# A change to a kernel

A Trainium2 kernel in raw Bass. Each change is traced through the code before it is run; then its result is given, and at the end why.

## The inputs

From the reference program:

~~~python
kernel_name = 'mk_adaln_ffn_d1_seqx_r2_2e9d1d'
~~~

The reference program's inputs, by name, type and shape:

~~~text
x: float32 [8, 512, 2048]
itok_B_0_23: int32 [8]
L0_cond_W: float32 [2048, 2048]
L0_cond_b: float32 [2048]
L0_cond_lora_As: float32 [32, 2048, 16]
L0_cond_lora_Bs: float32 [32, 16, 2048]
L0_ffn_route_w: float32 [8, 2048]
L0_ffn_A: float32 [8, 16, 2048]
L0_ffn_Bw: float32 [8, 2048, 16]
~~~

## The kernel

This version passes the check below. Lines that stand in the diff are not repeated here, as marked.

~~~python
from contextlib import ExitStack
import concourse.bass as bass
from concourse import mybir
ALU = mybir.AluOpType
ACT = mybir.ActivationFunctionType
AX_X = mybir.AxisListType.X
F32 = mybir.dt.float32
F32R = mybir.dt.float32r
I32 = mybir.dt.int32
P = 128
GROUP = 32
NGROUPS = P // GROUP
def adaln_ffn(nc, xT, slot_of, W, PT, bias, loraA, loraB, BwT, outT):
    NB, NQ, _, PC, T = xT.shape
    C = NQ * PC
    NP2 = C // 2
    NWB, NWH, _, WO, WI = W.shape
    E = 8
    R = 16
    ER = E * R
# ... lines 21 to 29 stand in the diff
    SRING = 4
    NWP = NWB * NWH
    PT_PARTS = [(0, 2), (2, 4), (4, 8), (8, 12), (12, 16)]
    NPT = len(PT_PARTS)
    OPEN = NWB // 2
    ORDER = [(blk, part) for part in range(NWH) for blk in range(OPEN)] + [
        (blk, part) for blk in range(OPEN, NWB) for part in range(NWH)]
    DONE = [max(n for n in range(NWP) if ORDER[n][0] == blk) + 1 for blk in range(NWB)]
    NPIECES = NB * NQ
    assert ER == P and WI == 2 * P and NWB == NP2 and NB * R == P and BIAS_ROW < GROUP
    ctx = ExitStack()
    with ctx:
        def sb(name, shape, dt=F32, scope=ctx):
            return scope.enter_context(nc.sbuf_tensor(name, shape, dt))
        def psum(name, shape):
            return ctx.enter_context(nc.psum_tensor(name, shape, F32))
        def sem(name):
            return ctx.enter_context(nc.semaphore(name))
        phase1 = ExitStack()
        w_ring = sb("w_ring", [P, WRING, WO, WI], F32, phase1)
        phase1.close()
        x_hi = sb("x_hi", [P, SRING, 2, T], F32R)
        x_lo = sb("x_lo", [P, SRING, 2, T], F32R)
        assert WRING == 2 * SRING and WO * WI == 2 * T
# ... lines 54 to 78 stand in the diff
        m_lo = sb("m_lo", [P, C, ER], F32R)
        ext = [sb(f"ext{i}", [P, C, GROUP]) for i in range(2)]
        la = sb("la", [P, NB, C, R])
# ... lines 82 to 107 stand in the diff
        d_w = [sem(f"d_w{i}") for i in range(WRING)]
# ... lines 109 to 122 stand in the diff
        def x_landed(eng, k):
            eng.wait_ge(d_x[k % XRING], 16 * (k // XRING + 1))
        def x_pair(u, j):
# ... lines 126 to 138 stand in the diff
            if blk == 3:
                return [(bank_r, 6, 1), (bank_l, 7, 1)]
            return [(bank_out[blk % 2], 2 * blk, 2)]
        M_LOTS = [sum(len(w_banks(b)) for b in range(blk + 1)) for blk in range(NWB)]
        def out_banks(u, j):
            nt = UNITS[u][2]
            if nt == T:
                return bank_out[j % 2][:, :, :]
            return bank_out[j // 2 % 2][:, j % 2, :].rearrange("p (i t) -> p i t", i=2)
        def pairs_added(u, j):
            if UNITS[u][2] == T:
                return NP2 * u + j - 1
            if UNITS[u - 1][2] == T and j < 4:
                return NP2 * u - 1 + j // 2
            return NP2 * u + j - 3
        block = ctx.enter_context(nc.Block())
        @block.sync
        def _(sp):
            def load_w(n):
                if n >= WRING:
                    sp.wait_ge(t_w, n - WRING + 1)
                blk, part = ORDER[n]
                if n == 0:
                    sp.dma_start(w_ring[:, 0, 0:WO // 2, :], W[blk, part, :, 0:WO // 2, :]).then_inc(d_w_first, 16)
                    sp.dma_start(w_ring[:, 0, WO // 2:WO, :], W[blk, part, :, WO // 2:WO, :]).then_inc(d_w[0], 16)
                else:
                    sp.dma_start(w_ring[:, n % WRING, :, :], W[blk, part]).then_inc(d_w[n % WRING], 16)
            def load_x(k):
                slot = k % XRING
# ... lines 168 to 174 stand in the diff
                sp.wait_ge(v_out, (k + 1) * (PC // 2))
                sp.dma_start(outT[k // NQ, k % NQ], x_ring[:, k % XRING, :, :]).then_inc(d_out[k % XRING], 16)
            for n in range(NWP):
                load_w(n)
                if n in (1, 3, 5):
                    k = 2 + n // 2
                    c0, c1 = PT_PARTS[k]
                    sp.dma_start(pt[:, c0:c1, :], PT[:, c0:c1, :]).then_inc(d_pt[k], 16)
                if n == 7:
                    sp.dma_start(bias_sb[:, :], bias).then_inc(d_bias, 16)
                if n == BW_AT:
                    sp.dma_start(bw_raw, BwT).then_inc(d_bw, 16)
                if n >= NWP - 4 * NQ and n % 4 == 3:
                    load_x((n - NWP + 4 * NQ) // 4)
            for k in range(NQ, XRING):
                load_x(k)
            LAG = 2
            LAST = NPIECES - NQ
            for k in range(LAST):
                store(k)
                if k >= LAG and k - LAG + XRING < NPIECES:
                    load_x(k - LAG + XRING)
            for u in range(NB - 1, NU):
                b, t0, nt = UNITS[u]
                for j in range(NP2):
                    sp.wait_ge(v_out, NP2 * u + j + 1)
                    q, c = 2 * j // PC, 2 * j % PC
                    sp.dma_start(outT[b, q, :, c:c + 2, t0:t0 + nt], x_pair(u, j)).then_inc(d_last, 16)
            for s in range(XRING):
                sp.wait_ge(d_out[s], 16 * len(range(s, LAST, XRING)))
# ... lines 205 to 230 stand in the diff
                if u == 2:
                    pool.wait_ge(d_la, 16 * (NB - 2))
# ... lines 233 to 254 stand in the diff
                c0, c1 = PT_PARTS[k]
                act.dma_start(pt[:, c0:c1, :], PT[:, c0:c1, :]).then_inc(d_pt[k], 16)
            act.dma_start(slots[:, :], slot_of).then_inc(d_slots, 16)
            act.wait_ge(d_slots, 16)
            slot = [act.value_load(slots[0:1, b:b + 1], min_val=0, max_val=NSLOTS - 1) for b in range(NB)]
            def load_a(b0, b1):
                for b in range(b0, b1):
                    act.dma_start(la[:, b, :, :].rearrange("p c r -> p (c r)"),
                                  loraA[bass.ds(slot[b], 1), :, :].rearrange("s p n -> p (s n)")).then_inc(
                                      d_la0 if b < 2 else d_la, 16)
            def copy(out, in_, done):
                act.activation(out, in_, ACT.Copy).then_inc(done, 1)
            def m_block(n):
                act.wait_ge(t_w, DONE[n])
                for bank, c, k in w_banks(n):
                    sums = bank[:, :, 0:PN] if k == 2 else bank[:, 0:PN].unsqueeze(1)
                    copy(m_hi[:, c:c + k, :], sums[:, :, E:PN], a_m)
# ... lines 272 to 292 stand in the diff
                m_block(n)
            def split_hi(u, j):
                b, _, nt = UNITS[u]
                g = NP2 * u + j
                if u == 0 and j < SRING:
                    act.wait_ge(t_w, NWP - WRING + j + 1)
                elif g >= SRING:
                    act.wait_ge(t_main, g - SRING + 1)
                x_landed(act, NQ * b + 2 * j // PC)
                copy(x_hi[:, g % SRING, :, 0:nt], x_pair(u, j), a_xhi)
            for j in range(SRING):
# ... lines 304 to 336 stand in the diff
                dve.tensor_tensor(out, a, b, ALU.subtract).then_inc(done, 1)
            def m_block(n):
                for i, (bank, c, k) in enumerate(w_banks(n)):
                    sums = bank[:, :, 0:PN] if k == 2 else bank[:, 0:PN].unsqueeze(1)
                    dve.wait_ge(a_m, 3 * (M_LOTS[n] - len(w_banks(n)) + i + 1))
                    sub(m_lo[:, c:c + k, :], sums[:, :, E:PN], m_hi[:, c:c + k, :], v_m)
            dve.memset(warm[:, :], 0.0).then_inc(v_warm, 1)
            dve.wait_ge(d_bias, 16)
            for c in range(C):
                for k in range(NPT):
                    if c == PT_PARTS[k][0]:
                        dve.wait_ge(d_pt[k], 16)
                if c == 0:
                    dve.tensor_scalar(pb_sum[0][:, :], pt[:, 0, :], bias_sb[:, 0:1], None, ALU.mult).then_inc(v_pb, 1)
                else:
                    dve.wait_ge(v_pb, c)
# ... lines 353 to 371 stand in the diff
                m_block(n)
            def split_lo(u, j):
                nt = UNITS[u][2]
                g = NP2 * u + j
                if u == 0 and j < SRING:
                    dve.wait_ge(t_w, NWP - SRING + j + 1)
                elif g >= SRING:
# ... lines 379 to 430 stand in the diff
                dve.tensor_tensor(x, out_banks(u, j), x, ALU.add).then_inc(v_out, 1)
            dve.wait_ge(g_const, CONSTS)
            for j in range(SRING):
# ... lines 434 to 449 stand in the diff
                weigh_lo(u)
                if u >= 1:
                    for j in range(NP2 - HELD[u] + 1, NP2):
                        add_x(u - 1, j)
            for j in range(NP2):
                add_x(NU - 1, j)
        @block.tensor
        def _(pe):
            mm = pe.matmul
            def w_piece(n):
                blk, part = ORDER[n]
                if part == 0 and blk >= OPEN:
                    pe.wait_ge(v_m, M_LOTS[blk - OPEN if blk < OPEN + 2 else blk - 2])
                halves = ((0, WO // 2), (WO // 2, WO)) if n == 0 else ((0, WO),)
                for o0, o1 in halves:
                    if o1 == WO:
                        pe.wait_ge(d_w[n % WRING], 16 * (n // WRING + 1))
                    else:
                        pe.wait_ge(d_w_first, 16)
                    for i in range(2):
                        bank = w_banks(blk)[i][0][:, 0:PN] if len(w_banks(blk)) == 2 else w_banks(blk)[0][0][:, i, 0:PN]
                        for o in range(o0, o1):
                            k = part * WO + o
                            for p in range(NPT):
                                if blk == 0 and i == 0 and k == PT_PARTS[p][0]:
                                    pe.wait_ge(d_pt[p], 16)
                            last = mm(bank, w_ring[:, n % WRING, o, i * P:(i + 1) * P],
                                      pt[:, k, :], start=(k == 0), stop=(k == C - 1))
                last.then_inc(t_w, 1)
            pe.wait_ge(v_warm, 1)
            for _ in range(WARM_UP):
                mm(bank_h[:, :], warm[:, 0:P], warm[:, :], start=True, stop=True)
            for n in range(BP_AT):
                w_piece(n)
            pe.wait_ge(g_lb, 1)
            pe.wait_ge(v_m, M_LOTS[OPEN - 1])
            for c in range(C):
                last = mm(bank_l[:, 0:PN], lb_cols[:, c, :, :].rearrange("p b r -> p (b r)"), pt[:, c, :],
                          start=(c == 0), stop=(c == C - 1))
# ... lines 489 to 505 stand in the diff
                if u == 0 and j < 2:
                    pe.wait_ge(v_m, M_LOTS[-1])
                else:
                    pe.wait_ge(v_out, pairs_added(u, j))
                if u == 0 and j == 0:
                    pe.wait_ge(v_bw, 1)
                if j == 0:
                    pe.wait_ge(v_whlo, u + 1)
                hi, lo = wh_hi[u % 2][:, 0:nt], wh_lo[u % 2][:, 0:nt]
                for i in range(2):
                    o = slice((2 * j + i) * P, (2 * j + i + 1) * P)
                    out = out_banks(u, j)[:, i, :]
                    mm(out, bw_hi[:, o], hi, start=True, stop=False)
                    mm(out, bw_hi[:, o], lo, start=False, stop=False)
# ... lines 520 to 529 stand in the diff
                        if c % PC == 0:
                            x_landed(pe, NQ * b + c // PC)
                        if u == 0 and c % 2 == 0:
                            pe.wait_ge(a_m, 3 * M_LOTS[c // 2])
                        last = mm(bank_e[g * GROUP:(g + 1) * GROUP, 0:nt], ext[u % 2][:, c, :], x_pair(u, c // 2)[:, c % 2, :],
# ... lines 535 to 541 stand in the diff
                for j in range(NP2):
                    g = NP2 * u + j
                    pe.wait_ge(v_xlo, g + 1)
                    for i in range(2):
                        c = 2 * j + i
                        hi, lo = x_hi[:, g % SRING, i, 0:nt], x_lo[:, g % SRING, i, 0:nt]
                        mm(h, m_hi[:, c, :], hi, start=(c == 0), stop=False)
                        mm(h, m_hi[:, c, :], lo, start=False, stop=False)
                        last = mm(h, m_lo[:, c, :], hi, start=False, stop=(c == C - 1))
                    last.then_inc(t_main, 1)
                    if j == LOG_AT:
# ... lines 553 to 569 stand in the diff
            for j in range(NP2):
                out_pair(NU - 1, j)
def kernel(x, itok_B_0_23, L0_cond_W, L0_cond_b, L0_cond_lora_As, L0_cond_lora_Bs, L0_ffn_route_w, L0_ffn_A, L0_ffn_Bw):
    import numpy as np
    import concourse.bacc as bacc
    from concourse.bass_utils import run_bass_kernel_spmd
    x, slot_of, W, bias, loraA, loraB, route_w, A, Bw = (np.asarray(a) for a in (
        x, itok_B_0_23, L0_cond_W, L0_cond_b, L0_cond_lora_As, L0_cond_lora_Bs, L0_ffn_route_w, L0_ffn_A, L0_ffn_Bw))
    nb, t, d = x.shape
    dout, din = W.shape
    nslots, _, r = loraA.shape
    e = route_w.shape[0]
    c, pc, wblock, wo = d // P, 4, 2 * P, 4
    arrays = {
        "xT": x.reshape(nb, t, c // pc, pc, P).transpose(0, 2, 4, 3, 1),
        "slot_of": slot_of.reshape(1, nb),
        "W": W.reshape(dout // (wo * P), wo, P, din // wblock, wblock).transpose(3, 0, 2, 1, 4),
        "PT": np.concatenate([route_w, A.reshape(e * r, dout)]).reshape(e * r + e, dout // P, P).transpose(2, 1, 0),
        "bias": bias.reshape(dout // P, P).T,
        "loraA": loraA.reshape(nslots, c, P, r).transpose(0, 2, 1, 3).reshape(nslots, P, c * r),
        "loraB": loraB.reshape(nslots, r, dout // P, P).transpose(0, 3, 2, 1).reshape(nslots, P, dout // P * r),
        "BwT": Bw.transpose(0, 2, 1).reshape(e * r, dout),
    }
    arrays = {name: np.ascontiguousarray(a) for name, a in arrays.items()}
    nc = bacc.Bacc("TRN2", target_bir_lowering=False, num_devices=1)
    ins = [nc.dram_tensor(name, a.shape, mybir.dt.from_np(a.dtype), kind="ExternalInput").ap() for name, a in arrays.items()]
    outT = nc.dram_tensor("outT", arrays["xT"].shape, F32, kind="ExternalOutput").ap()
    adaln_ffn(nc, *ins, outT)
    got = run_bass_kernel_spmd(nc, [arrays], core_ids=[0]).results[0]["outT"]
    return np.ascontiguousarray(got.transpose(0, 4, 1, 3, 2).reshape(nb, t, d))
~~~

## The check

Each version is built for the chip and then run in the instruction-level simulator with its race detector on. The run must end, and the outputs must be finite and agree with the reference within bounds. A version can fail by a data race, a semaphore race, a deadlock, NaN or inf, wrong values, a read of memory that it has not written, or a refusal by the build. The simulator fills memory that was never written with NaN and refuses most reads of bytes that still belong to an earlier tile. The race detector takes semaphore waits and drains, with what follows from them, as order. Queue order serves between TensorE's matmuls and transposes, except in the row-tile case below; on another engine it does not order a compute instruction's write after an earlier compute instruction's read, whatever the distance. It also counts as data races, when nothing orders them, two engines on one PSUM bank and 32-partition quadrant, reads included; two matmuls from different row tiles of one tiling mode into one bank and quadrant; and two Pool instructions in which different Q7 cores both read or both write the same 16 partitions, the cores being counted from each operand's start partition. A wait on an engine's compute instruction covers its earlier compute instructions. Most reads of SBUF or PSUM bytes last written under another tensor's name are refused, padding included.

## Change 1, to the kernel above

~~~diff
--- before.py
+++ after.py
@@ -21,9 +21,7 @@
     PN = ER + E
     SCALING = 32 / R
     NSLOTS = loraA.shape[0]
-    TQ = T // P
     BIAS_ROW = E + R
-    BLK = T // GROUP
     STACK = 3 * GROUP
     XRING = 12
     WRING = 8
@@ -54,25 +52,26 @@
         x_ring = sb("x_ring", [P, XRING, PC, T])
         lb = x_ring[:, 8, :, :].rearrange("p c t -> p (c t)").rearrange("p (b c r) -> p b c r", b=NB, c=C)
         bw_raw = x_ring[:, 9, :, :].rearrange("p c t -> p (c t)")
-        place = x_ring[:, 10, 0:2, :].rearrange("p c t -> p (c t)").rearrange("p (b g j) -> p b g j", b=NB, g=NGROUPS)
         lb_cols = x_ring[:, 11, :, :].rearrange("p c t -> p (c t)").rearrange("p (c b r) -> p c b r", b=NB, c=C)
-        EARLY = range(8, 12)
+        EARLY = (8, 9, 11)
         phase1 = ExitStack()
         pt = sb("pt", [P, C, PN], F32, phase1)
-        g_a = sb("g_a", [P, NB, PN], F32, phase1)
+        g_a = sb("g_a", [GROUP, NB, PN], F32, phase1)
         bp = sb("bp", [P, PN], F32, phase1)
-        gz = sb("gz", [P, PN], F32, phase1)
+        pb = sb("pb", [1, PN], F32, phase1)
         warm = sb("warm", [P, T], mybir.dt.bfloat16, phase1)
-        z_route = sb("z_route", [P, PN], F32, phase1)
-        to_bias_row = sb("to_bias_row", [P, NGROUPS, GROUP], F32, phase1)
-        spread0 = sb("spread0", [P, E, R], F32, phase1)
+        ones = sb("ones", [P, 1], F32, phase1)
+        beats0 = sb("beats0", [P, E, R], F32, phase1)
         phase1.close()
-        e_part = sb("e_part", [GROUP, NGROUPS, T])
-        logt = sb("logt", [GROUP, BLK, GROUP])
+        e_top = sb("e_top", [2 * GROUP, T])
+        e_two = sb("e_two", [2 * GROUP, T])
+        e_odd = sb("e_odd", [GROUP, T])
+        e_sum = sb("e_sum", [GROUP, T])
         wh_hi = [sb(f"wh_hi{i}", [P, T], F32R) for i in range(2)]
         wh_lo = [sb(f"wh_lo{i}", [P, T], F32R) for i in range(2)]
-        h_sb = sb("h_sb", [P, T])
-        assert C * PN + NB * PN + 3 * PN + 2 * P + T // 2 <= 10 * T, "the second lot covers the first"
+        wh = sb("wh", [P, T])
+        w_sb = sb("w_sb", [P, T])
+        assert C * PN + NB * PN + 2 * PN + P + 1 + T // 2 <= 10 * T, "the second lot covers the first"
         pb_sum = [sb(f"pb_sum{i}", [P, PN]) for i in range(2)]
         bias_sb = sb("bias_sb", [P, C])
         m_hi = sb("m_hi", [P, C, ER], F32R)
@@ -82,26 +81,18 @@
         bw_hi = sb("bw_hi", [P, C * P], F32R)
         bw_lo = sb("bw_lo", [P, C * P], F32R)
         g_st = sb("g_st", [P, NB, PN], F32R)
-        e_bias = sb("e_bias", [GROUP, 1])
+        e_bias = sb("e_bias", [2 * GROUP, 1])
         e_st = sb("e_st", [STACK, T], F32R)
         slots = sb("slots", [1, NB], I32)
-        prefer = sb("prefer", [GROUP, E])
-        top = sb("top", [GROUP, BLK])
-        top_split = sb("top_split", [GROUP, BLK, 2], F32R)
-        is_top = sb("is_top", [GROUP, BLK, E])
-        score = sb("score", [GROUP, BLK, E])
-        best = sb("best", [GROUP, BLK])
-        one_hot = sb("one_hot", [GROUP, BLK, E])
-        spread = sb("spread", [P, ER], F32R)
-        w_tok = sb("w_tok", [GROUP, BLK, GROUP])
-        w_rows = sb("w_rows", [GROUP, T])
-        w_er = sb("w_er", [P, T], F32R)
+        beats = sb("beats", [P, ER], F32R)
+        all_beaten = sb("all_beaten", [P, 1])
+        logits = sb("logits", [P, T])
+        ahead = sb("ahead", [P, T], F32R)
         bank_e = psum("bank_e", [P, T])
         bank_h = psum("bank_h", [P, T])
         bank_r = psum("bank_r", [P, T])
         bank_l = psum("bank_l", [P, T])
         bank_out = [psum(f"bank_out{i}", [P, 2, T]) for i in range(2)]
-        g_banks = [(bank_e, 0, 3), (bank_h, 3, 6), (bank_r, 6, NB)]
         d_slots, d_bias, d_bw, d_lb, d_la0, d_la = (sem(n) for n in ("d_slots", "d_bias", "d_bw", "d_lb", "d_la0", "d_la"))
         d_pt = [sem(f"d_pt{i}") for i in range(NPT)]
         d_w_first = sem("d_w_first")
@@ -109,14 +100,15 @@
         d_x = [sem(f"d_x{i}") for i in range(XRING)]
         d_out = [sem(f"d_out{i}") for i in range(XRING)]
         d_last = sem("d_last")
+        d_g = sem("d_g")
         g_zero, g_const, g_lb, g_ext = sem("g_zero"), sem("g_const"), sem("g_lb"), sem("g_ext")
-        g_sum = sem("g_sum")
-        t_pb, t_bp, t_g, t_w = (sem(n) for n in ("t_pb", "t_bp", "t_g", "t_w"))
-        t_ext, t_main, t_log, t_stack, t_route, t_out = (sem(n) for n in ("t_ext", "t_main", "t_log", "t_stack", "t_route", "t_out"))
-        a_spread, a_bp, a_ghi, a_bw, a_m = (sem(n) for n in ("a_spread", "a_bp", "a_ghi", "a_bw", "a_m"))
-        a_xhi, a_e, a_ehi, a_w, a_h, a_wh = (sem(n) for n in ("a_xhi", "a_e", "a_ehi", "a_w", "a_h", "a_wh"))
-        v_warm, v_pb, v_gz, v_g, v_glo, v_elo, v_bw, v_m, v_xlo, v_top, v_route, v_wh, v_whlo, v_out = (
-            sem(n) for n in ("v_warm", "v_pb", "v_gz", "v_g", "v_glo", "v_elo", "v_bw", "v_m", "v_xlo", "v_top", "v_route", "v_wh", "v_whlo", "v_out"))
+        t_pb, t_bp, t_w = (sem(n) for n in ("t_pb", "t_bp", "t_w"))
+        t_ext, t_main, t_log, t_rival, t_stack, t_count, t_out = (
+            sem(n) for n in ("t_ext", "t_main", "t_log", "t_rival", "t_stack", "t_count", "t_out"))
+        a_beats, a_bp, a_ghi, a_bw, a_m = (sem(n) for n in ("a_beats", "a_bp", "a_ghi", "a_bw", "a_m"))
+        a_xhi, a_top, a_odd, a_ehi, a_log, a_wh = (sem(n) for n in ("a_xhi", "a_top", "a_odd", "a_ehi", "a_log", "a_wh"))
+        v_warm, v_pb, v_glo, v_bw, v_m, v_xlo, v_two, v_sum, v_elo, v_ahead, v_w, v_wh, v_whlo, v_out = (
+            sem(n) for n in ("v_warm", "v_pb", "v_glo", "v_bw", "v_m", "v_xlo", "v_two", "v_sum", "v_elo", "v_ahead", "v_w", "v_wh", "v_whlo", "v_out"))
         UNITS = [(b, 0, T) for b in range(NB - 1)] + [(NB - 1, t, T // 2) for t in (0, T // 2)]
         NU = len(UNITS)
         HELD = [2] * (NU - 1) + [3]
@@ -126,13 +118,12 @@
             b, t0, nt = UNITS[u]
             k = NQ * b + 2 * j // PC
             return x_ring[:, k % XRING, 2 * j % PC:2 * j % PC + 2, t0:t0 + nt]
-        CONSTS = E + 1 + 1 + NGROUPS + 1 + 2
         WARM_UP = 6
         BW_AT = 19
-        BP_AT, G_AT = 20, 24
-        EHI_AT, ELO_AT, LOG_AT, W_AT = 5, 1, 4, 3
-        SUMS = 3
-        TOPS = 9
+        BP_AT = 20
+        TWO_AT, ODD_AT, SUM_AT, EHI_AT, ELO_AT = 0, 0, 1, 1, 2
+        LOG_AT, AHEAD_AT, COUNT_AT, W_AT = 4, 5, 6, 7
+        CONSTS = 1 + (2 + E - 1) + 1 + (E - 1) + 1
         def w_banks(blk):
             if blk == 2:
                 return [(bank_e, 4, 1), (bank_h, 5, 1)]
@@ -168,7 +159,7 @@
                 if k >= XRING:
                     sp.wait_ge(d_out[slot], 16 * (k // XRING))
                 elif slot in EARLY:
-                    sp.wait_ge(t_g, len(g_banks))
+                    sp.wait_ge(t_bp, 1)
                     sp.wait_ge(v_bw, 1)
                 sp.dma_start(x_ring[:, slot, :, :], xT[k // NQ, k % NQ]).then_inc(d_x[slot], 16)
             def store(k):
@@ -205,26 +196,28 @@
             sp.wait_ge(d_last, 16 * NP2 * (NU - NB + 1))
         @block.gpsimd
         def _(pool):
-            zeroed = (place, to_bias_row[:, :, :], z_route[:, :], e_bias[:, :], spread0[:, :, :], w_tok[:, :, :], w_er[:, :].bitcast(F32),
-                      ext[0][:, :, :], ext[1][:, :, :])
+            zeroed = (e_bias[:, :], g_a[:, :, :], ext[0][:, :, :], ext[1][:, :, :])
             for t in zeroed:
                 pool.memset(t, 0.0).then_inc(g_zero, 1)
-            for e in range(E):
-                pool.memset(prefer[:, e:e + 1], float(E - e)).then_inc(g_const, 1)
-            pool.wait_ge(g_zero, len(zeroed))
-            pool.memset(to_bias_row[:, :, BIAS_ROW:BIAS_ROW + 1], 1.0).then_inc(g_const, 1)
-            def where_zero(ap, value, base, pattern):
-                pool.affine_select(out=ap, in_=ap, compare_op=ALU.not_equal, fill=value, base=base,
-                                   pattern=pattern, channel_multiplier=1).then_inc(g_const, 1)
-            where_zero(place[:, :, :, E:E + R], SCALING, 0, [[-R, NB], [0, NGROUPS], [-1, R]])
-            where_zero(e_bias[:, :], 1.0, -BIAS_ROW, [[0, 1]])
-            for g in range(NGROUPS):
-                if g:
-                    pool.wait_ge(g_const, E + 3 + g)
-                where_zero(z_route[:, 0:E], 1.0, -GROUP * g, [[-1, E]])
-            where_zero(spread0[:, :, :], 1.0, 0, [[-1, E], [0, R]])
-            pool.wait_ge(g_const, CONSTS - 1)
-            where_zero(spread0[:, :, :], 1.0, -E, [[-1, E], [0, R]])
+            pool.memset(ones[:, :], 1.0).then_inc(g_const, 1)
+            pool.memset(beats0[:, :, :], 1.0).then_inc(g_zero, 1)
+            pool.memset(all_beaten[:, :], -0.5).then_inc(g_zero, 1)
+            pool.wait_ge(g_zero, len(zeroed) + 2)
+            def select(ap, keep, value, base, pattern, channel=1):
+                pool.affine_select(out=ap, in_=ap, compare_op=keep, fill=value, base=base,
+                                   pattern=pattern, channel_multiplier=channel).then_inc(g_const, 1)
+            select(e_bias[:, :], ALU.not_equal, 1.0, -BIAS_ROW, [[0, 1]])
+            select(g_a[:, :, 0:E], ALU.not_equal, 1.0, 0, [[0, NB], [-1, E]])
+            select(beats0[:, :, :], ALU.is_ge, 0.0, 0, [[-R, E], [0, R]])
+            pool.wait_ge(g_const, 4)
+            select(beats0[:, :, :], ALU.is_ge, 0.0, -1, [[R + 1, E], [0, R]], -1)
+            for e in range(1, E):
+                pool.wait_ge(g_const, 4 + e)
+                select(beats0[:, 0:e, :], ALU.not_equal, -1.0, -R * e, [[-1, e], [0, R]])
+            for e in range(1, E):
+                if e >= 2:
+                    pool.wait_ge(g_const, 4 + E + e - 2)
+                select(all_beaten[:, :], ALU.is_ge, e - 0.5, R * e - 1, [[0, 1]], -1)
             pool.wait_ge(d_lb, 16 * NB)
             pool.tensor_copy(lb_cols, lb.rearrange("p b c r -> p c b r")).then_inc(g_lb, 1)
             def load_ext(u):
@@ -233,22 +226,9 @@
                 if u >= 2:
                     pool.wait_ge(t_ext, u - 1)
                 pool.tensor_copy(ext[u % 2][:, :, E:E + R], la[:, UNITS[u][0], :, :]).then_inc(g_ext, 1)
-            def add_groups(u):
-                nt = UNITS[u][2]
-                part = e_part[:, :, 0:nt]
-                pool.wait_ge(a_e, NGROUPS * u + 2)
-                pool.tensor_tensor(part[:, 0, :], part[:, 0, :], part[:, 1, :], ALU.add).then_inc(g_sum, 1)
-                pool.wait_ge(a_e, NGROUPS * u + 4)
-                pool.tensor_tensor(part[:, 2, :], part[:, 2, :], part[:, 3, :], ALU.add).then_inc(g_sum, 1)
-                pool.wait_ge(g_sum, SUMS * u + 2)
-                pool.tensor_tensor(part[:, 0, :], part[:, 0, :], part[:, 2, :], ALU.add).then_inc(g_sum, 1)
             pool.wait_ge(d_la0, 16 * 2)
-            load_ext(0)
-            load_ext(1)
             for u in range(NU):
-                add_groups(u)
-                if u + 2 < NU:
-                    load_ext(u + 2)
+                load_ext(u)
         @block.scalar
         def _(act):
             for k in range(2):
@@ -272,21 +252,28 @@
                     for i in range(2):
                         copy(ext[i][:, c:c + k, 0:E], sums[:, :, 0:E], a_m)
             act.wait_ge(g_const, CONSTS)
-            copy(spread[:, :], spread0[:, :, :].rearrange("p e r -> p (e r)"), a_spread)
+            copy(beats[:, :], beats0[:, :, :].rearrange("p e r -> p (e r)"), a_beats)
             for n in range(NWB):
-                if n == 1:
+                if n == 0:
+                    act.wait_ge(t_w, 2)
                     for b in range(NB):
                         act.dma_start(lb[:, b, :, :].rearrange("p c r -> p (c r)"),
                                       loraB[bass.ds(slot[b], 1), :, :].rearrange("s p n -> p (s n)")).then_inc(d_lb, 16)
                     load_a(0, 2)
                 if n == BP_AT // NWH:
                     act.wait_ge(t_bp, 1)
-                    copy(bp[:, :], bank_l[:, 0:PN], a_bp)
-                if n == G_AT // NWH:
+                    act.activation(bp[:, :], bank_l[:, 0:PN], ACT.Copy, scale=float(SCALING)).then_inc(a_bp, 1)
+                    act.wait_ge(t_pb, 1)
+                    copy(pb[:, :], bank_r[0:1, 0:PN], a_bp)
+                    act.wait_ge(a_bp, 2)
+                    for b in range(NB):
+                        act.dma_start(g_a[E:E + R, b, :], bp[b * R:(b + 1) * R, :]).then_inc(d_g, 16)
+                    act.dma_start(g_a[BIAS_ROW:BIAS_ROW + 1, :, :], pb[:, :].unsqueeze(1).broadcast_to([1, NB, PN])).then_inc(d_g, 16)
                     load_a(2, NB)
                 if n == NWB - 1:
-                    act.wait_ge(v_g, len(g_banks))
-                    copy(g_st[:, :, :], g_a[:, :, :], a_ghi)
+                    act.wait_ge(d_g, 16 * (NB + 1))
+                    for i in range(2):
+                        copy(g_st[i * GROUP:(i + 1) * GROUP, :, :], g_a[:, :, :], a_ghi)
                 if n == NWB - 2:
                     act.wait_ge(d_bw, 16)
                     copy(bw_hi[:, :], bw_raw, a_bw)
@@ -304,33 +291,35 @@
                 split_hi(0, j)
             for u, (b, _, nt) in enumerate(UNITS):
                 act.wait_ge(t_ext, u + 1)
-                act.activation(e_part[:, 0, 0:nt], bank_e[0:GROUP, 0:nt], ACT.Identity, bias=e_bias[:, 0:1]).then_inc(a_e, 1)
-                for g in range(1, NGROUPS):
-                    copy(e_part[:, g, 0:nt], bank_e[g * GROUP:(g + 1) * GROUP, 0:nt], a_e)
-                for j in range(SRING, NP2):
-                    split_hi(u, j)
+                if u >= 1:
+                    act.wait_ge(v_two, u)
+                act.activation(e_top[:, 0:nt], bank_e[2 * GROUP:4 * GROUP, 0:nt], ACT.Identity,
+                               bias=e_bias[:, 0:1]).then_inc(a_top, 1)
+                for j in range(NP2):
+                    if j == ODD_AT:
+                        act.wait_ge(v_two, u + 1)
+                        if u >= 1:
+                            act.wait_ge(v_sum, u)
+                        copy(e_odd[:, 0:nt], e_two[GROUP:2 * GROUP, 0:nt], a_odd)
+                    if j < SRING:
+                        split_hi(u, SRING + j)
+                    elif u + 1 < NU:
+                        split_hi(u + 1, j - SRING)
                     if j == EHI_AT:
-                        act.wait_ge(g_sum, SUMS * (u + 1))
+                        act.wait_ge(v_sum, u + 1)
                         if u >= 1:
                             act.wait_ge(t_stack, u)
-                        copy(e_st[0:GROUP, 0:nt], e_part[:, 0, 0:nt], a_ehi)
-                        copy(e_st[2 * GROUP:3 * GROUP, 0:nt], e_part[:, 0, 0:nt], a_ehi)
-                for j in range(SRING):
-                    if j == W_AT:
-                        act.wait_ge(v_route, u + 1)
+                        copy(e_st[0:GROUP, 0:nt], e_sum[:, 0:nt], a_ehi)
+                        copy(e_st[2 * GROUP:3 * GROUP, 0:nt], e_sum[:, 0:nt], a_ehi)
+                    if j == LOG_AT:
+                        act.wait_ge(t_log, u + 1)
                         if u >= 1:
-                            act.wait_ge(t_route, u)
-                        copy(w_er[0:GROUP, 0:nt], w_rows[:, 0:nt], a_w)
-                    if u + 1 < NU:
-                        split_hi(u + 1, j)
-                act.wait_ge(t_main, NP2 * (u + 1))
-                if u >= 1:
-                    act.wait_ge(v_whlo, u)
-                copy(h_sb[:, 0:nt], bank_h[:, 0:nt], a_h)
+                            act.wait_ge(v_w, u)
+                        copy(logits[:, 0:nt], bank_l[:, 0:nt], a_log)
                 act.wait_ge(v_wh, u + 1)
                 if u >= 2:
                     act.wait_ge(t_out, NP2 * (u - 1))
-                copy(wh_hi[u % 2][:, 0:nt], h_sb[:, 0:nt], a_wh)
+                copy(wh_hi[u % 2][:, 0:nt], wh[:, 0:nt], a_wh)
         @block.vector
         def _(dve):
             def sub(out, a, b, done):
@@ -353,19 +342,9 @@
                     dve.scalar_tensor_tensor(out=pb_sum[c % 2][:, :], in0=pt[:, c, :], scalar=bias_sb[:, c:c + 1],
                                              in1=pb_sum[(c - 1) % 2][:, :], op0=ALU.mult, op1=ALU.add).then_inc(v_pb, 1)
             for n in range(NWB):
-                if n == G_AT // NWH:
-                    dve.wait_ge(t_pb, 1)
-                    dve.tensor_tensor(gz[:, :], bank_r[:, 0:PN], z_route[:, :], ALU.add).then_inc(v_gz, 1)
-                    dve.wait_ge(v_gz, 1)
-                    for i, (bank, b0, b1) in enumerate(g_banks):
-                        dve.wait_ge(t_g, i + 1)
-                        sums = bank[:, 0:(b1 - b0) * PN].rearrange("p (b n) -> p b n", n=PN)
-                        dve.tensor_tensor(g_a[:, b0:b1, :], sums, gz[:, :].unsqueeze(1).broadcast_to([P, b1 - b0, PN]),
-                                          ALU.add).then_inc(v_g, 1)
                 if n == NWB - 1:
                     dve.wait_ge(a_ghi, 1)
-                    low = slice(2 * GROUP, 3 * GROUP)
-                    sub(g_st[low, :, :], g_a[low, :, :], g_st[low, :, :], v_glo)
+                    sub(g_st[2 * GROUP:3 * GROUP, :, :], g_a[:, :, :], g_st[0:GROUP, :, :], v_glo)
                 if n == NWB - 2:
                     dve.wait_ge(a_bw, 1)
                     sub(bw_lo[:, :], bw_raw, bw_hi[:, :], v_bw)
@@ -379,52 +358,47 @@
                     dve.wait_ge(t_main, g - SRING + 1)
                 dve.wait_ge(a_xhi, g + 1)
                 sub(x_lo[:, g % SRING, :, 0:nt], x_pair(u, j), x_hi[:, g % SRING, :, 0:nt], v_xlo)
+            def sum_two(u):
+                nt = UNITS[u][2]
+                dve.wait_ge(a_top, u + 1)
+                if u >= 1:
+                    dve.wait_ge(a_odd, u)
+                dve.tensor_tensor(e_two[:, 0:nt], bank_e[0:2 * GROUP, 0:nt], e_top[:, 0:nt], ALU.add).then_inc(v_two, 1)
+            def sum_all(u):
+                nt = UNITS[u][2]
+                dve.wait_ge(a_odd, u + 1)
+                if u >= 1:
+                    dve.wait_ge(a_ehi, 2 * u)
+                dve.tensor_tensor(e_sum[:, 0:nt], e_two[0:GROUP, 0:nt], e_odd[:, 0:nt], ALU.add).then_inc(v_sum, 1)
             def split_e(u):
                 nt = UNITS[u][2]
                 dve.wait_ge(a_ehi, 2 * u + 1)
                 if u >= 1:
                     dve.wait_ge(t_stack, u)
-                sub(e_st[GROUP:2 * GROUP, 0:nt], e_part[:, 0, 0:nt], e_st[0:GROUP, 0:nt], v_elo)
-            def choose(u):
-                nt = UNITS[u][2]
-                k = nt // GROUP
-                over_e = lambda ap: ap.unsqueeze(2).broadcast_to([GROUP, k, E])
-                seen = logt[:, 0:k, 0:E]
-                hi, lo = top_split[:, 0:k, 0], top_split[:, 0:k, 1]
-                dve.wait_ge(t_log, u + 1)
-                n = TOPS * u
-                dve.transpose(logt[:, 0:k, :].rearrange("p k c -> p (k c)"), bank_l[0:GROUP, 0:nt]).then_inc(v_top, 1)
-                dve.wait_ge(v_top, n + 1)
-                dve.tensor_reduce(top[:, 0:k], seen, AX_X, ALU.max).then_inc(v_top, 1)
-                dve.wait_ge(v_top, n + 2)
-                dve.tensor_tensor(is_top[:, 0:k, :], seen, over_e(top[:, 0:k]), ALU.is_ge).then_inc(v_top, 1)
-                dve.tensor_copy(hi, top[:, 0:k]).then_inc(v_top, 1)
-                dve.wait_ge(v_top, n + 3)
-                dve.tensor_tensor(score[:, 0:k, :], is_top[:, 0:k, :], prefer[:, :].unsqueeze(1).broadcast_to([GROUP, k, E]),
-                                  ALU.mult).then_inc(v_top, 1)
-                dve.wait_ge(v_top, n + 4)
-                dve.tensor_tensor(lo, top[:, 0:k], hi, ALU.subtract).then_inc(v_top, 1)
-                dve.wait_ge(v_top, n + 5)
-                dve.tensor_reduce(best[:, 0:k], score[:, 0:k, :], AX_X, ALU.max).then_inc(v_top, 1)
-                dve.wait_ge(v_top, n + 7)
-                dve.tensor_tensor(one_hot[:, 0:k, :], score[:, 0:k, :], over_e(best[:, 0:k]), ALU.is_equal).then_inc(v_top, 1)
-                dve.wait_ge(v_top, n + 8)
-                dve.tensor_tensor(w_tok[:, 0:k, 0:2 * E].rearrange("p k (i e) -> p k i e", e=E),
-                                  one_hot[:, 0:k, :].unsqueeze(2).broadcast_to([GROUP, k, 2, E]),
-                                  top_split[:, 0:k, :].unsqueeze(3).broadcast_to([GROUP, k, 2, E]), ALU.mult).then_inc(v_top, 1)
-                dve.wait_ge(v_top, n + 9)
-                if u >= 1:
-                    dve.wait_ge(a_w, u)
-                dve.transpose(w_rows[:, 0:nt], w_tok[:, 0:k, :].rearrange("p k c -> p (k c)")).then_inc(v_route, 1)
+                sub(e_st[GROUP:2 * GROUP, 0:nt], e_sum[:, 0:nt], e_st[0:GROUP, 0:nt], v_elo)
+            def compare(u):
+                nt = UNITS[u][2]
+                dve.wait_ge(a_log, u + 1)
+                dve.wait_ge(t_rival, u + 1)
+                if u >= 1:
+                    dve.wait_ge(t_count, u)
+                dve.tensor_tensor(ahead[:, 0:nt], logits[:, 0:nt], bank_r[:, 0:nt], ALU.is_gt).then_inc(v_ahead, 1)
+            def weight(u):
+                nt = UNITS[u][2]
+                dve.wait_ge(t_count, u + 1)
+                dve.scalar_tensor_tensor(out=w_sb[:, 0:nt], in0=bank_r[:, 0:nt], scalar=all_beaten[:, 0:1], in1=logits[:, 0:nt],
+                                         op0=ALU.is_ge, op1=ALU.mult).then_inc(v_w, 1)
             def weigh(u):
                 nt = UNITS[u][2]
-                dve.wait_ge(a_h, u + 1)
-                dve.wait_ge(t_route, u + 1)
-                dve.tensor_tensor(h_sb[:, 0:nt], h_sb[:, 0:nt], bank_r[:, 0:nt], ALU.mult).then_inc(v_wh, 1)
+                dve.wait_ge(t_main, NP2 * (u + 1))
+                dve.wait_ge(v_w, u + 1)
+                if u >= 1:
+                    dve.wait_ge(a_wh, u)
+                dve.tensor_tensor(wh[:, 0:nt], bank_h[:, 0:nt], w_sb[:, 0:nt], ALU.mult).then_inc(v_wh, 1)
             def weigh_lo(u):
                 nt = UNITS[u][2]
                 dve.wait_ge(a_wh, u + 1)
-                sub(wh_lo[u % 2][:, 0:nt], h_sb[:, 0:nt], wh_hi[u % 2][:, 0:nt], v_whlo)
+                sub(wh_lo[u % 2][:, 0:nt], wh[:, 0:nt], wh_hi[u % 2][:, 0:nt], v_whlo)
             def add_x(u, j):
                 x = x_pair(u, j)
                 dve.wait_ge(t_out, NP2 * u + j + 1)
@@ -434,16 +408,22 @@
                 split_lo(0, j)
             for u in range(NU):
                 for j in range(NP2):
+                    if j == TWO_AT:
+                        sum_two(u)
+                    if j == SUM_AT:
+                        sum_all(u)
+                    if j == ELO_AT:
+                        split_e(u)
+                    if j == AHEAD_AT:
+                        compare(u)
+                    if j == W_AT:
+                        weight(u)
                     if j < SRING:
                         split_lo(u, SRING + j)
                     elif u + 1 < NU:
                         split_lo(u + 1, j - SRING)
                     if u >= 1 and 1 <= j <= NP2 - HELD[u]:
                         add_x(u - 1, j - 1)
-                    if j == ELO_AT:
-                        split_e(u)
-                    if j == LOG_AT:
-                        choose(u)
                 weigh(u)
                 if u >= 1:
                     add_x(u - 1, NP2 - HELD[u])
@@ -489,17 +469,8 @@
             last.then_inc(t_bp, 1)
             pe.wait_ge(v_pb, C)
             pe.wait_ge(g_const, CONSTS)
-            mm(bank_r[:, 0:PN], to_bias_row[:, :, :].rearrange("p g j -> p (g j)"), pb_sum[(C - 1) % 2][:, :],
-               start=True, stop=True).then_inc(t_pb, 1)
-            for n in range(BP_AT, G_AT):
-                w_piece(n)
-            pe.wait_ge(a_bp, 1)
-            pe.wait_ge(v_gz, 1)
-            for bank, b0, b1 in g_banks:
-                for b in range(b0, b1):
-                    last = mm(bank[:, (b - b0) * PN:(b - b0 + 1) * PN], place[:, b, :, :], bp[:, :], start=True, stop=True)
-                last.then_inc(t_g, 1)
-            for n in range(G_AT, NWP):
+            mm(bank_r[0:1, 0:PN], ones[:, :], pb_sum[(C - 1) % 2][:, :], start=True, stop=True).then_inc(t_pb, 1)
+            for n in range(BP_AT, NWP):
                 w_piece(n)
             def out_pair(u, j):
                 nt = UNITS[u][2]
@@ -520,10 +491,12 @@
                     last = mm(out, bw_lo[:, o], hi, start=False, stop=True)
                 last.then_inc(t_out, 1)
             pe.wait_ge(v_glo, 1)
+            pe.wait_ge(a_beats, 1)
             for u, (b, _, nt) in enumerate(UNITS):
                 pe.wait_ge(g_ext, u + 1)
                 if u >= 1:
-                    pe.wait_ge(a_e, NGROUPS * u)
+                    pe.wait_ge(a_top, u)
+                    pe.wait_ge(v_two, u)
                 for r in range(C // NGROUPS):
                     for g in range(NGROUPS):
                         c = r * NGROUPS + g
@@ -535,7 +508,7 @@
                                   start=(r == 0), stop=(r == C // NGROUPS - 1))
                 last.then_inc(t_ext, 1)
                 if u >= 1:
-                    pe.wait_ge(a_h, u)
+                    pe.wait_ge(v_wh, u)
                 else:
                     pe.wait_ge(v_m, M_LOTS[-1])
                 h = bank_h[:, 0:nt]
@@ -553,17 +526,20 @@
                         pe.wait_ge(a_ehi, 2 * (u + 1))
                         pe.wait_ge(v_elo, u + 1)
                         if u >= 1:
-                            pe.wait_ge(v_top, TOPS * (u - 1) + 1)
-                        mm(bank_l[:, 0:nt], g_st[0:STACK, b, 0:P], e_st[:, 0:nt], start=True, stop=True).then_inc(t_log, 1)
-                        mm(h, g_st[0:STACK, b, E:PN], e_st[:, 0:nt], start=False, stop=False).then_inc(t_stack, 1)
+                            pe.wait_ge(a_log, u)
+                            pe.wait_ge(v_w, u)
+                        route = g_st[0:STACK, b, 0:E]
+                        e_all = e_st[:, 0:nt]
+                        mm(bank_l[:, 0:nt], route.unsqueeze(2).broadcast_to([STACK, E, R]), e_all,
+                           start=True, stop=True).then_inc(t_log, 1)
+                        mm(bank_r[:, 0:nt], route.unsqueeze(1).broadcast_to([STACK, R, E]), e_all,
+                           start=True, stop=True).then_inc(t_rival, 1)
+                        mm(h, g_st[0:STACK, b, E:PN], e_all, start=False, stop=False).then_inc(t_stack, 1)
                     if u >= 1 and 1 <= j <= NP2 - HELD[u]:
                         out_pair(u - 1, j - 1)
-                pe.wait_ge(a_w, u + 1)
-                if u >= 1:
-                    pe.wait_ge(v_wh, u)
-                else:
-                    pe.wait_ge(a_spread, 1)
-                mm(bank_r[:, 0:nt], spread[:, :], w_er[:, 0:nt], start=True, stop=True).then_inc(t_route, 1)
+                    if j == COUNT_AT:
+                        pe.wait_ge(v_ahead, u + 1)
+                        mm(bank_r[:, 0:nt], beats[:, :], ahead[:, 0:nt], start=True, stop=True).then_inc(t_count, 1)
                 if u >= 1:
                     for j in range(NP2 - HELD[u], NP2):
                         out_pair(u - 1, j)
~~~

### Trace

1. The hunks, in order.
   - TQ and BLK go.
   - `place` leaves x_ring slot 10, and EARLY becomes (8, 9, 11).
   - Phase-1 tensors: g_a shrinks to 32 rows; pb, ones and beats0 are new. The second lot gets e_top, e_two, e_odd, e_sum, wh and w_sb.
   - The top-1 helpers go; beats, all_beaten, logits and ahead arrive.
   - Semaphores are renamed and d_g is added. CONSTS and the *_AT constants change.
   - load_x waits on t_bp instead of t_g.
   - Pool: new memsets and selects; add_groups goes.
   - ScalarE: lb load at n == 0, bp/pb copies, DMAs into g_a, two g_st copies, a new unit loop.
   - VectorE: the gz/g_a sums go; sum_two, sum_all, compare and weight arrive.
   - TensorE: a one-row pb matmul, no place matmuls, and route matmuls into bank_l and bank_r plus a count matmul.

2. Sizes. WO=4 and WI=256 give T=512; PN=136, C=16, NB=8, NP2=8, NWP=32. The first lot is 2176+1088+272+128+1+256 = 3921 words, under 10T = 5120. The second lot is ten T-wide tensors, exactly 10T, so the overlay holds.

3. Overlay hazards. pt covers e_top to e_sum and the start of wh_hi[0]; TensorE finishes with pt before t_ext, and ScalarE waits for `t_ext`. g_a is at words 2176 to 3264, under wh_hi and wh_lo[0]. Its last readers are the g_st copies and the v_glo subtract. wh_hi is written after `act.wait_ge(v_wh, u + 1)`, whose producer is later than v_glo on VectorE. bp and pb are read by DMAs that `d_g` at 16*9 covers before a_ghi. This closes.

4. g_a contents. Pool zeroes all 32 rows and puts ones on the diagonal of rows 0 to 7. ScalarE waits `g_const, CONSTS` before its DMAs write rows 8 to 23 and 24. Rows 25 to 31 stay zero. Nine DMAs increment d_g, and the wait takes the full 144, so no partial count is used. Closed.

5. Does VectorE waiting only `a_ghi, 1` leave g_st rows 32 to 63 unguarded? VectorE reads rows 0 to 31 only, written by i=0. TensorE reads all 96 rows after `a_ehi, 2*(u+1)`, a later ScalarE instruction, which covers the second copy.

6. g_const counts on Pool, by hand. ones gives 1, e_bias 2, g_a 3, first beats0 select 4. `pool.wait_ge(g_const, 4)` covers the first beats0 select; the second makes 5. In the loop, e=1 waits 5 and makes 6, e=2 waits 6 and makes 7, e=7 waits 11 and makes 12. Each in-place select waits for its predecessor exactly. The seven all_beaten selects then make 13 to 19, and CONSTS = 1+9+1+7+1 = 19 agrees, so consumers are correct.

7. The waits among the all_beaten selects. The line is `if e >= 2: pool.wait_ge(g_const, 4 + E + e - 2)`. For e=1 there is no wait; the memset is covered by `g_zero, len(zeroed) + 2` = 6, all six memsets. It makes g_const 13. For e=2 the wait is 4+8+0 = 12, the value that the beats0 select e=7 leaves. The e=1 select on all_beaten is not covered. For e=3 the wait is 13, covering e=1 but not e=2. For e=7 it is 17, while its predecessor makes 18. Every trip is one short.

8. Does something else order the e=1 and e=2 selects? Both use `out=ap, in_=ap` on the whole of all_beaten, so e=2 reads what e=1 writes, and writes what e=1 reads. Between them stands only the wait on 12, already met by an instruction before e=1. No drain or other semaphore is there. The check's queue order serves TensorE only, and a Pool write after an earlier Pool read is not ordered by it. The Trainium skill's GPSIMD reference adds that consecutive Pool instructions are no barrier between cores; here each core touches its own partitions, so values may survive, but the check asks for order. The suspicion stands.

9. Is the value itself right? Rows with p ≥ 16e, where R*e-1-p < 0, fail `is_ge` and take e-0.5, so the threshold is e-0.5 for group e. The beats matrix has 1 for R*m ≤ p below the group's end, -1 for the first row of earlier groups. It is finite, and its selects are fully ordered, as step 6 shows.

10. The unit loop. bank_e is reused after `a_top, u` and `v_two, u`; bank_l after `a_log, u`; bank_r after `v_w, u`, and the count matmul after `v_ahead, u+1`; bank_h after `v_wh, u`. e_two is rewritten after a_odd; its VectorE reader sum_all precedes v_sum, which ScalarE waited for before the next a_top. e_sum's earlier VectorE read precedes v_wh, waited for before that a_top too. Closed.

11. Progress. In trip u, TensorE reaches the route matmuls at j=4, needing v_elo from VectorE's j=2. ScalarE copies logits at its j=4, and compare at j=5 follows. TensorE counts at j=6 after v_ahead, and VectorE weighs at j=7. No cycle appears. At start, ScalarE waits for `t_w, 2`; the first pieces need pt and W only, and g_lb is needed after piece 19.

12. Operands. The one-row matmul output starts at partition 0; the ScalarE read of bank_e starts at 64 with 64 rows; scalar_tensor_tensor has one PSUM tensor input and SBUF inputs starting at partition 0. The route operands repeat columns by zero steps within one partition; for a zero step in the stationary operand the Trainium skill does not say, but partitions still come from dim 0. No refusal shows.

13. Weighing. The off-by-one wait of step 7 is met in Pool's setup, before any unit, on every schedule. No earlier build fault was found. The forecast is a data race on all_beaten between two neighbouring Pool selects.

Verdict before the run: it fails with a data race (chance of passing: 5 in 100).

### Result

The version was refused by the build.

~~~text
AssertionError: matmul: the stationary operand (lhsT) lowers to [[1088, 96], [1, 8], [0, 16]], which must be a [K, M] pattern with exactly one free dimension (got 3 dims including the partition dim); slice or rearrange lhsT so its free dims merge (the compiler back end: "RHS AP can only have one free dimension")
  line 573, in kernel: adaln_ffn(nc, *ins, outT)
  line 436, in adaln_ffn: @block.tensor
  line 533, in _: mm(bank_l[:, 0:nt], route.unsqueeze(2).broadcast_to([STACK, E, R]), e_all,
~~~

## Trying a fix

The message refuses the stationary operand [[1088, 96], [1, 8], [0, 16]]: row step 1088 = NB * PN = 8 * 136, 96 = STACK partitions, then E = 8 columns with step 1 and R = 16 repeats with step 0. Steps 1 and 0 cannot merge into one free dimension. Change 1 brought this in with `route.unsqueeze(2).broadcast_to([STACK, E, R])`. The bank_r matmul has the same slip, [0, 16] before [1, 8]. One repair is to store both 128-column orders in SBUF. Both orders for all batches would take 8192 bytes per partition, and the printed tensors leave about half of that. One pair, refilled by VectorE each unit, takes 1024. It waits for the g_st writers and the previous t_rival; TensorE waits for the copies. The short all_beaten wait of step 7 is also mended, to 4 + E + e - 1.

~~~diff
--- before.py
+++ after.py
@@ -87,4 +87,6 @@
         beats = sb("beats", [P, ER], F32R)
         all_beaten = sb("all_beaten", [P, 1])
+        own_st = sb("own_st", [STACK, E, R], F32R)
+        rival_st = sb("rival_st", [STACK, R, E], F32R)
         logits = sb("logits", [P, T])
         ahead = sb("ahead", [P, T], F32R)
@@ -102,4 +104,5 @@
         d_last = sem("d_last")
         d_g = sem("d_g")
+        v_route = sem("v_route")
         g_zero, g_const, g_lb, g_ext = sem("g_zero"), sem("g_const"), sem("g_lb"), sem("g_ext")
         t_pb, t_bp, t_w = (sem(n) for n in ("t_pb", "t_bp", "t_w"))
@@ -217,5 +220,5 @@
             for e in range(1, E):
                 if e >= 2:
-                    pool.wait_ge(g_const, 4 + E + e - 2)
+                    pool.wait_ge(g_const, 4 + E + e - 1)
                 select(all_beaten[:, :], ALU.is_ge, e - 0.5, R * e - 1, [[0, 1]], -1)
             pool.wait_ge(d_lb, 16 * NB)
@@ -377,4 +380,13 @@
                     dve.wait_ge(t_stack, u)
                 sub(e_st[GROUP:2 * GROUP, 0:nt], e_sum[:, 0:nt], e_st[0:GROUP, 0:nt], v_elo)
+            def repeat_route(u):
+                if u == 0:
+                    dve.wait_ge(a_ghi, 2)
+                    dve.wait_ge(v_glo, 1)
+                else:
+                    dve.wait_ge(t_rival, u)
+                route = g_st[0:STACK, UNITS[u][0], 0:E]
+                dve.tensor_copy(own_st[:, :, :], route.unsqueeze(2).broadcast_to([STACK, E, R])).then_inc(v_route, 1)
+                dve.tensor_copy(rival_st[:, :, :], route.unsqueeze(1).broadcast_to([STACK, R, E])).then_inc(v_route, 1)
             def compare(u):
                 nt = UNITS[u][2]
@@ -414,4 +426,5 @@
                         sum_all(u)
                     if j == ELO_AT:
+                        repeat_route(u)
                         split_e(u)
                     if j == AHEAD_AT:
@@ -529,9 +542,9 @@
                             pe.wait_ge(a_log, u)
                             pe.wait_ge(v_w, u)
-                        route = g_st[0:STACK, b, 0:E]
+                        pe.wait_ge(v_route, 2 * (u + 1))
                         e_all = e_st[:, 0:nt]
-                        mm(bank_l[:, 0:nt], route.unsqueeze(2).broadcast_to([STACK, E, R]), e_all,
+                        mm(bank_l[:, 0:nt], own_st[:, :, :].rearrange("p e r -> p (e r)"), e_all,
                            start=True, stop=True).then_inc(t_log, 1)
-                        mm(bank_r[:, 0:nt], route.unsqueeze(1).broadcast_to([STACK, R, E]), e_all,
+                        mm(bank_r[:, 0:nt], rival_st[:, :, :].rearrange("p r e -> p (r e)"), e_all,
                            start=True, stop=True).then_inc(t_rival, 1)
                         mm(h, g_st[0:STACK, b, E:PN], e_all, start=False, stop=False).then_inc(t_stack, 1)
~~~

Both stationary operands become contiguous runs of 128 columns over 96 partitions, in the same column orders, so the logits are unchanged. The copies precede split_e in VectorE's j=2, and their overwrite waits for the last matmul reading them, so no cycle or race is expected. The pair adds 1024 bytes per partition to about 209000 of about 212800. The corrected Pool wait asks for 13 at e=2. The remaining risk is a fault that the refusal hid. Chance of passing: 80 in 100.

The patched version passed the check.

The run confirms that the patched version builds and passes the check; it was not run on a chip. The two stored orders cure the refusal. They give up the copy-free broadcast view: VectorE makes two copies in every unit, though the last two units share batch NB - 1. ScalarE, which fills part of `g_st`, could make them instead. The `all_beaten` wait was changed in the same run, so that hunk is not proven alone.

## Why change 1 failed

Two free dims with counts above 1 merge only if the outer step equals inner step × inner count. A zero-step repeat beside a step-1 run of columns fails that in either order: 1 against 0 × 16, or 0 against 1 × 8. The rule that the stationary operand has exactly one free dim comes from the message, which quotes the compiler back end.

Before the change the matmul into `bank_l` took `g_st[0:STACK, b, 0:P]`, a single run of step 1, and the spreading over rows used `spread[:, :]`, a stored tensor.

On a chip. The build refuses this version, so no program exists and nothing reaches a chip.

The trace in hindsight. Step 12 went wrong at "No refusal shows." Its remark that "The route operands repeat columns by zero steps within one partition" is true, but it checked the partition dim and took the free dims as unrestricted. Writing out the pattern from `g_st`'s shape and `broadcast_to([STACK, E, R])` would have shown two free dims that cannot merge. The removed `place[:, b, :, :]` is no precedent: its `[32, 4], [1, 32]` merges into `[1, 128]`.

Step 13's "No earlier build fault was found" falls with it.

Step 9 misread `beats0`. Column group m, `beats0[:, m, :]`, holds 1 only in rows 16m to 16m + m − 1, and −1 in row 16e + m for each later e.

The off-by-one of steps 7 and 8 is sound as counting. The select for e leaves 12 + e, while the next wait asks one less. The patched version waits for `4 + E + e - 1`, so it lacks this fault. The forecast race itself was never seen in a run, since the build refused the version first.

To carry over. When a change hands matmul a broadcast or multi-dim view as `lhsT`, write out its [step, count] pairs and check that the free dims merge into one. Do this before tracing any run-time order, since the build comes first.
